# Feed-forward phase: the third layernorm's transposes moved from the tensor engine and PSUM to 32x32 vector-engine transposes, with an earlier norm schedule

A Trainium2 kernel in raw Bass, reviewed for correctness before it was run.

## The reference

~~~python
import numpy as np
import jax
import jax.numpy as jnp
def _softmax(x, axis=-1):
    return jax.nn.softmax(x, axis=axis)
def _gelu(x):
    return jax.nn.gelu(x, approximate=True)
def _silu(x):
    return jax.nn.silu(x)
def _sigmoid(x):
    return jax.nn.sigmoid(x)
def _layernorm(x, axis=-1, eps=1e-05):
    m = jnp.mean(x, axis=axis, keepdims=True)
    v = jnp.var(x, axis=axis, keepdims=True)
    return (x - m) / jnp.sqrt(v + eps)
def _scatter_add(tgt, idx, src, axis=0):
    return tgt.at[idx].add(src)
def _segment_sum(src, seg, n):
    return jax.ops.segment_sum(src, seg, n)
kernel_name = 'mk_decoder_preln_d1_seqx_r2_945b1c'
def setup_inputs(seed: int=0):
    np.random.seed(seed)
    _w = jnp.asarray
    def _rec_inputs():
        import jax
        import jax.numpy as jnp
        _rk = jax.random.key(seed)
        x = -0.0002928 + 1 * jax.random.normal(jax.random.fold_in(_rk, 1), (4, 1024, 512), jnp.float32)
        _lenS = 1024 - jax.random.randint(jax.random.fold_in(_rk, 7), (4,), 0, max(1, 1024 // 4) + 1, jnp.int32)
        _lenS2 = 64 - jax.random.randint(jax.random.fold_in(_rk, 8), (4,), 0, max(1, 64 // 4) + 1, jnp.int32)
        _ctx_1024P = jax.random.normal(jax.random.fold_in(_rk, 11), (4, 16, 512), jnp.float32)
        _ctx_1024c = jax.random.dirichlet(jax.random.fold_in(_rk, 511), 0.3 * jnp.ones((16,), jnp.float32), (4, 64))
        _ctx_1024t = jnp.einsum('bsk,bkd->bsd', _ctx_1024c, _ctx_1024P)
        _ctx_1024t = _ctx_1024t * jax.lax.rsqrt(jnp.mean(jnp.square(_ctx_1024t)) + 1e-12) * 0.953939
        ctx_1024 = -1.39393e-06 + 0.999914 * (_ctx_1024t + 0.3 * jax.random.normal(jax.random.fold_in(_rk, 611), (4, 64, 512), jnp.float32))
        _validS = jnp.arange(1024)[None, :] < _lenS[:, None]
        _validS2 = jnp.arange(64)[None, :] < _lenS2[:, None]
        _causal = jnp.tril(jnp.ones((1024, 1024), dtype=bool))
        mask_Bx1xSxS2_ik1 = jnp.where(jnp.broadcast_to(_validS2[:, None, None, :], (4, 1, 1024, 64)), 1, 0).astype(jnp.int32)
        return (x, ctx_1024, mask_Bx1xSxS2_ik1)
    x, ctx_1024, mask_Bx1xSxS2_ik1 = _rec_inputs()
    def _L0_attn_setup():
        import jax, jax.numpy as jnp
        import numpy as np
        B, S, E, H, BS = (4, 2048, 512, 512, 128)
        key = jax.random.key(seed)
        k1, k2, k3, k4 = jax.random.split(key, 4)
        x = jax.random.normal(k1, (B, S, E), dtype=jnp.float32)
        W_qkv = jax.random.normal(k2, (E, 3 * H), dtype=jnp.float32) * E ** (-0.5)
        W_out = jax.random.normal(k3, (H, H), dtype=jnp.float32) * H ** (-0.5)
        b_out = jax.random.normal(k4, (H,), dtype=jnp.float32) * 0.01
        return {'x': x, 'W_qkv': W_qkv, 'W_out': W_out, 'b_out': b_out}
    _L0_attn_all = _L0_attn_setup()
    _L0_attn_in = {k: v for k, v in _L0_attn_all.items() if k in ('W_qkv', 'W_out', 'b_out')}
    del _L0_attn_all
    def _L0_xattn_setup():
        import jax, jax.numpy as jnp
        import numpy as np
        HIDDEN = 512
        HEADS = 16
        HEAD_DIM = HIDDEN // HEADS
        SCALE = HEAD_DIM ** (-0.5)
        NEG_INF = -1000000000.0
        def _split_heads(x):
            B, S, _ = x.shape
            return x.reshape(B, S, HEADS, HEAD_DIM).transpose(0, 2, 1, 3)
        key = jax.random.key(seed)
        ks = jax.random.split(key, 12)
        B, Sq, Sk = (2, 1024, 1024)
        inp = {'query': jax.random.normal(ks[0], (B, Sq, HIDDEN), jnp.float32), 'key': jax.random.normal(ks[1], (B, Sk, HIDDEN), jnp.float32), 'value': jax.random.normal(ks[2], (B, Sk, HIDDEN), jnp.float32), 'mask': jax.random.randint(ks[3], (B, 1, Sq, Sk), 0, 2, jnp.int32), 'Wq': jax.random.normal(ks[4], (HIDDEN, HIDDEN), jnp.float32) * 0.02, 'bq': jax.random.normal(ks[5], (HIDDEN,), jnp.float32) * 0.02, 'Wk': jax.random.normal(ks[6], (HIDDEN, HIDDEN), jnp.float32) * 0.02, 'bk': jax.random.normal(ks[7], (HIDDEN,), jnp.float32) * 0.02, 'Wv': jax.random.normal(ks[8], (HIDDEN, HIDDEN), jnp.float32) * 0.02, 'bv': jax.random.normal(ks[9], (HIDDEN,), jnp.float32) * 0.02, 'Wo': jax.random.normal(ks[10], (HIDDEN, HIDDEN), jnp.float32) * 0.02}
        return inp
    _L0_xattn_all = _L0_xattn_setup()
    _L0_xattn_in = {k: v for k, v in _L0_xattn_all.items() if k in ('Wq', 'bq', 'Wk', 'bk', 'Wv', 'bv', 'Wo')}
    del _L0_xattn_all
    def _L0_ffn_setup():
        import jax, jax.numpy as jnp
        import numpy as np
        N_EMBD = 512
        N_STATE = 2048
        key = jax.random.key(seed)
        k_x, k_w1, k_b1, k_w2, k_b2 = jax.random.split(key, 5)
        x = jax.random.normal(k_x, (4, 1024, N_EMBD), dtype=jnp.float32)
        w1 = jax.random.normal(k_w1, (N_EMBD, N_STATE), dtype=jnp.float32) * (1.0 / np.sqrt(N_EMBD))
        b1 = jax.random.normal(k_b1, (N_STATE,), dtype=jnp.float32) * 0.02
        w2 = jax.random.normal(k_w2, (N_STATE, N_EMBD), dtype=jnp.float32) * (1.0 / np.sqrt(N_STATE))
        b2 = jax.random.normal(k_b2, (N_EMBD,), dtype=jnp.float32) * 0.02
        return {'x': x, 'w1': w1, 'b1': b1, 'w2': w2, 'b2': b2}
    _L0_ffn_all = _L0_ffn_setup()
    _L0_ffn_in = {k: v for k, v in _L0_ffn_all.items() if k in ('w1', 'b1', 'w2', 'b2')}
    del _L0_ffn_all
    return {'x': x, 'ctx_1024': ctx_1024, 'mask_Bx1xSxS2_ik1': mask_Bx1xSxS2_ik1, 'L0_attn_W_qkv': _L0_attn_in['W_qkv'], 'L0_attn_W_out': _L0_attn_in['W_out'], 'L0_attn_b_out': _L0_attn_in['b_out'], 'L0_xattn_Wq': _L0_xattn_in['Wq'], 'L0_xattn_bq': _L0_xattn_in['bq'], 'L0_xattn_Wk': _L0_xattn_in['Wk'], 'L0_xattn_bk': _L0_xattn_in['bk'], 'L0_xattn_Wv': _L0_xattn_in['Wv'], 'L0_xattn_bv': _L0_xattn_in['bv'], 'L0_xattn_Wo': _L0_xattn_in['Wo'], 'L0_ffn_w1': _L0_ffn_in['w1'], 'L0_ffn_b1': _L0_ffn_in['b1'], 'L0_ffn_w2': _L0_ffn_in['w2'], 'L0_ffn_b2': _L0_ffn_in['b2']}
def reference(x, ctx_1024, mask_Bx1xSxS2_ik1, L0_attn_W_qkv, L0_attn_W_out, L0_attn_b_out, L0_xattn_Wq, L0_xattn_bq, L0_xattn_Wk, L0_xattn_bk, L0_xattn_Wv, L0_xattn_bv, L0_xattn_Wo, L0_ffn_w1, L0_ffn_b1, L0_ffn_w2, L0_ffn_b2):
    import jax
    import jax.numpy as jnp
    def _L0_attn_ref(x, W_qkv, W_out, b_out):
        import jax, jax.numpy as jnp
        import numpy as np
        B, S, E, H, BS = (4, 2048, 512, 512, 128)
        b, s, e = x.shape
        h = W_out.shape[1]
        nb = s // BS
        qkv = x @ W_qkv
        q, k, v = jnp.split(qkv, 3, axis=-1)
        def blk(t):
            return t.reshape(b, nb, BS, h)
        scale = h ** (-0.5)
        scores = jnp.einsum('bnqd,bnkd->bnqk', blk(q), blk(k)) * scale
        causal = jnp.tril(jnp.ones((BS, BS), dtype=bool))
        scores = jnp.where(causal, scores, -jnp.inf)
        scores = scores - jnp.max(scores, axis=-1, keepdims=True)
        p = jnp.exp(scores)
        p = p / (jnp.sum(p, axis=-1, keepdims=True) + 1e-06)
        out = jnp.einsum('bnqk,bnkd->bnqd', p, blk(v)).reshape(b, s, h)
        return out @ W_out.T + b_out
    def _L0_xattn_ref(query, key, value, mask, Wq, bq, Wk, bk, Wv, bv, Wo):
        import jax, jax.numpy as jnp
        import numpy as np
        HIDDEN = 512
        HEADS = 16
        HEAD_DIM = HIDDEN // HEADS
        SCALE = HEAD_DIM ** (-0.5)
        NEG_INF = -1000000000.0
        def _split_heads(x):
            B, S, _ = x.shape
            return x.reshape(B, S, HEADS, HEAD_DIM).transpose(0, 2, 1, 3)
        B, Sq, _ = query.shape
        q = _split_heads(query @ Wq.T + bq)
        k = _split_heads(key @ Wk.T + bk)
        v = _split_heads(value @ Wv.T + bv)
        scores = jnp.einsum('bhqd,bhkd->bhqk', q, k) * SCALE
        scores = jnp.where(mask == 0, NEG_INF, scores)
        attn = jax.nn.silu(scores)
        out = jnp.einsum('bhqk,bhkd->bhqd', attn, v)
        out = out.transpose(0, 2, 1, 3).reshape(B, Sq, HIDDEN)
        return out @ Wo.T
    def _L0_ffn_ref(x, w1, b1, w2, b2):
        import jax, jax.numpy as jnp
        import numpy as np
        N_EMBD = 512
        N_STATE = 2048
        h = jax.nn.gelu(jnp.einsum('bse,eh->bsh', x, w1) + b1, approximate=False)
        return jnp.einsum('bsh,he->bse', h, w2) + b2
    x = x + _L0_attn_ref(_layernorm(x, axis=-1), L0_attn_W_qkv, L0_attn_W_out, L0_attn_b_out)
    x = x + _L0_xattn_ref(_layernorm(x, axis=-1), ctx_1024, ctx_1024, mask_Bx1xSxS2_ik1, L0_xattn_Wq, L0_xattn_bq, L0_xattn_Wk, L0_xattn_bk, L0_xattn_Wv, L0_xattn_bv, L0_xattn_Wo)
    x = x + _L0_ffn_ref(_layernorm(x, axis=-1), L0_ffn_w1, L0_ffn_b1, L0_ffn_w2, L0_ffn_b2)
    return x
_drawn_inputs = setup_inputs
def setup_inputs(seed=0):
    import zlib
    import numpy as np
    out = dict(_drawn_inputs(seed))
    spreads = {}
    factors = {'L0_attn_b_out': 6.182, 'L0_xattn_bq': 3.485, 'L0_ffn_b1': 5.32, 'L0_ffn_b2': 3.717}
    for name, (base, spread) in spreads.items():
        noise = np.random.default_rng([zlib.crc32(name.encode()), seed]).standard_normal(out[name].shape)
        drawn = base * np.exp(spread * noise) if base else spread * noise
        out[name] = jnp.asarray(drawn.astype(out[name].dtype))
    for name, factor in factors.items():
        out[name] = (out[name] * factor).astype(out[name].dtype)
    return out
~~~

## The kernel before

This version passed the check below.

Parts that the change does not touch are left out, as marked.

~~~python
import concourse.bass as bass
from concourse import mybir
from contextlib import ExitStack
P = 128
BATCH, SEQ, E = 4, 1024, 512
EC = E // P
TILE = 512
NB = TILE // P
TILES = BATCH * SEQ // TILE
TILES_PER_BATCH = SEQ // TILE
KEYS = 64
HEADS, HEAD_DIM = 16, 32
PAIRS = HEADS // 2
HEADS_PER_CHUNK = P // HEAD_DIM
FF = 2048
FC = FF // P
LN_EPS = 1e-5
DEN_EPS = 1e-6
SELF_SCALE = float(E) ** -0.5
CROSS_SCALE = float(HEAD_DIM) ** -0.5
MASKED = -3.0e38
WARM_UP = 9
STAGES = 3
VALUE_BANK = (1, 2, 3, 4)
SELF_BANK = (0, 7)
KEY_BANK = (3, 4)
SCORE_BANK = (0, 1, 2, 3, 5, 6, 7, 0)
OUT_BANK = (3, 4, 5, 1)
BLOCK_BANK = (6, 7, 0, 2)
PROJ_BANK = (3, 4, 5, 1)
LAST_SCORE_BANK = (0, 1, 2, 3, 5, 6, 7, 4)
LAST_OUT_BANK = (0, 1, 5, 6)
LAST_PROJ_BANK = (2, 3, 0, 1)
FIRST_BANK = (4, 5, 6, 7)
LN3_BANK = (7, 5, 6, 4)
def decoder_layer_program(nc, x, ctxT, mask, wqkvT, woutT, b_out, xwqT, bq, xwkT, bk, xwvT, bv, xwoT,
                          w1, b1, w2, b2, out):
    fp32, fp32r, i32 = mybir.dt.float32, mybir.dt.float32r, mybir.dt.int32
    ALU, ACT, AX = mybir.AluOpType, mybir.ActivationFunctionType, mybir.AxisListType
    def product(pe, out_ap, lhs, rhs, start, stop):
        pe.matmul(out_ap, lhs[1], rhs[0], start=start, stop=False)
        pe.matmul(out_ap, lhs[0], rhs[1], start=False, stop=False)
        return pe.matmul(out_ap, lhs[0], rhs[0], start=False, stop=stop)
    def f(ap):
        return ap.bitcast(fp32)
    def cols(n, width=P):
        return slice(n * width, (n + 1) * width)
    x_blocks = x.rearrange("b (n p) e -> (b n) p e", p=P)
    out_blocks = out.rearrange("b (n p) e -> (b n) p e", p=P)
    x2_dram = nc.dram_tensor("x2_dram", (TILES * NB, P, E), fp32).ap()
    keys_dram = nc.dram_tensor("keys_dram", (BATCH, P, EC * KEYS), fp32).ap()
    values_dram = nc.dram_tensor("values_dram", (BATCH, P, E), fp32).ap()
    whole = ExitStack()
    with whole:
        def names(stack):
            def sb(name, shape, dt=fp32):
                return stack.enter_context(nc.sbuf_tensor(name, shape, dt))
            def pair(name, shape):
                return sb(name + "_hi", shape, fp32r), sb(name + "_lo", shape, fp32r)
            def sem(name):
                return stack.enter_context(nc.semaphore(name))
            return sb, pair, sem
        def at(hl, *index):
            return tuple(part[(slice(None),) + index] for part in hl)
        sb, pair, sem = names(whole)
        bank = [whole.enter_context(nc.psum_tensor(f"bank{i}", [P, TILE], fp32)) for i in range(8)]
        ident = sb("ident", [P, P])
        resid = sb("resid", [P, 2, NB, E])
        zn = sb("zn", [P, NB, E])
        zT_parts = sb("zT", [P, 2, EC, TILE], fp32r)
        zT = zT_parts[:, 0, :, :], zT_parts[:, 1, :, :]
        w1_raw = sb("w1_raw", [P, STAGES, EC, P])
        w2_raw = sb("w2_raw", [P, STAGES, E])
        w1_parts = sb("w1_parts", [P, FC, 2, EC, P], fp32r)
        stats, stats1 = sb("stats", [P, NB, 6]), sb("stats1", [P, NB, 6])
        mv1, mv2, mv3 = sb("mv1", [P, NB, 2]), sb("mv2", [P, NB, 2]), sb("mv3", [P, NB, 2])
# ... lines 77 to 85 left out
        ln1, ln2, ln3 = (tuple(sem(f"{n}_{what}") for what in ("stats", "mv", "ve", "rstd", "ready"))
                         for n in ("ln1", "ln2", "ln3"))
        z1_ready, z2_ready, z3_ready = ln1[4], ln2[4], ln3[4]
        z1T_done, z1T_hi, z1T_lo = sem("z1T_done"), sem("z1T_hi"), sem("z1T_lo")
        z2T_done, z2T_hi, z2T_lo = sem("z2T_done"), sem("z2T_hi"), sem("z2T_lo")
        z3T_done, z3T_hi, z3T_lo = sem("z3T_done"), sem("z3T_hi"), sem("z3T_lo")
        filled = sem("filled")
        def chunks(ap):
            return ap.rearrange("p (c t) -> p c t", c=EC)
        def norm_stats(dve, rows_of, mv, ln, t):
            for i in range(NB):
                dve.bn_stats(stats[:, i, :], rows_of(i)).then_inc(ln[0], 1)
            dve.wait_ge(ln[0], NB * t)
            dve.nop(nofuse=True)
            for i in range(NB):
                dve.bn_aggr(mv[:, i, :], stats[:, i, :]).then_inc(ln[1], 1)
        def norm_rstd(pool, mv, ve, rstd, ln, t):
            pool.wait_ge(ln[1], NB * (t + 1))
            pool.nop(nofuse=True)
            pool.tensor_scalar(ve[:, :], mv[:, :, 1], LN_EPS, None, ALU.add).then_inc(ln[2], 1)
            pool.wait_ge(ln[2], t + 1)
            pool.tensor_tensor(rstd[:, :], ve[:, :], minus_half[:, :], ALU.pow).then_inc(ln[3], 1)
        def norm_rows(dve, rows_of, mv, rstd, ln, t):
            dve.wait_ge(ln[3], t + 1)
            for i in range(NB):
                dve.tensor_scalar(zn[:, i, :], rows_of(i), mv[:, i, 0:1], rstd[:, i:i + 1],
                                  ALU.subtract, ALU.mult).then_inc(ln[4], 1)
        def transposed_rows(pe, ready, t, i, to_bank, done):
            pe.wait_ge(ready, NB * t + i + 1)
            for c in range(EC):
                last = pe.transpose(bank[to_bank][:, cols(c)], zn[:, i, cols(c)], ident[:, :])
            last.then_inc(done, 1)
        def transpose_high(act, i, from_bank, done, made, t):
            act.wait_ge(done, NB * t + i + 1)
            act.activation(zT[0][:, :, cols(i)], chunks(bank[from_bank][:, :]), ACT.Copy).then_inc(made, 1)
        def transpose_low(dve, i, from_bank, hi_made, made, t):
            dve.wait_ge(hi_made, NB * t + i + 1)
            dve.tensor_tensor(zT[1][:, :, cols(i)], chunks(bank[from_bank][:, :]), f(zT[0][:, :, cols(i)]),
                              ALU.subtract).then_inc(made, 1)
        def transposed_chunks(pe, t, first_bank):
            pe.wait_ge(z1_ready, NB * (t + 1))
            for c in range(EC):
                for i in range(NB):
                    last = pe.transpose(bank[first_bank + c][:, cols(i)], zn[:, i, cols(c)], ident[:, :])
                last.then_inc(z1T_done, 1)
        def chunk_high(act, t, c, first_bank):
            act.wait_ge(z1T_done, EC * t + c + 1)
            act.activation(zT[0][:, c, :], bank[first_bank + c][:, :], ACT.Copy).then_inc(z1T_hi, 1)
        def chunk_low(dve, t, c, first_bank):
            dve.wait_ge(z1T_hi, EC * t + c + 1)
            dve.tensor_tensor(zT[1][:, c, :], bank[first_bank + c][:, :], f(zT[0][:, c, :]), ALU.subtract
                              ).then_inc(z1T_lo, 1)
        def load_ff_weights(sp, c):
            s = c % STAGES
            sp.dma_start(w1_raw[:, s, :, :], w1[:, cols(c)].rearrange("(c p) n -> p c n", p=P)
                         ).then_inc(w1_loaded[s], 16)
            sp.dma_start(w2_raw[:, s, :], w2[cols(c), :]).then_inc(w2_loaded[s], 16)
        def w1_chunk(c, *k):
            return tuple(w1_parts[(slice(None), c, s) + k] for s in range(2))
        def w1_high(act, c):
            act.wait_ge(w1_loaded[c % STAGES], 16 * (c // STAGES + 1))
            act.activation(w1_chunk(c)[0], w1_raw[:, c % STAGES, :, :], ACT.Copy).then_inc(w1_hi, 1)
        def w1_low(dve, c):
            dve.wait_ge(w1_hi, c + 1)
# ... lines 150 to 154 left out
        with layer:
# ... lines 156 to 176 left out
            RAWS = 2 * NB
# ... lines 178 to 188 left out
            with setup:
                sb, pair, sem = names(setup)
                PARTS = 8
# ... lines 192 to 201 left out
                CHUNKS = [wqkvT[h * E + c * P:h * E + (c + 1) * P, :] for c in range(EC) for h in (0, 1)]
# ... lines 203 to 205 left out
                WO_CHUNK = len(CHUNKS) - EC
                WVO_CHUNK, VALUES_CHUNK = 2 * EC, 4 * EC
                SETUP_ONLY = 5 * EC
                TARGET = [at(part, n % PARTS) for n in range(SETUP_ONLY)]
                TARGET += [at(w, c) for w in (wk, wq, wo) for c in range(EC)]
                with nc.Block() as block:
# ... lines 212 to 228 left out
                    def _(act):
                        def split_high(n):
                            act.wait_ge(raw_loaded[n % RAWS], 16 * (n // RAWS + 1))
                            if PARTS <= n < SETUP_ONLY:
                                act.wait_ge(part_used, (n - PARTS) // 2 + 1)
                            act.activation(TARGET[n][0], raw(n), ACT.Copy).then_inc(split_hi, 1)
                        def evacuate_high(hl, banks, done, made):
                            act.wait_ge(done, 1)
                            for m in range(EC):
                                act.activation(hl[0][:, m, :], bank[banks + m][:, :], ACT.Copy).then_inc(made, 1)
                        for n in range(8):
                            split_high(n)
# ... lines 241 to 255 left out
                    def _(dve):
# ... lines 257 to 260 left out
                        def evacuate_low(hl, banks, hi, made):
                            for m in range(EC):
                                dve.wait_ge(hi, m + 1)
                                dve.tensor_tensor(hl[1][:, m, :], bank[banks + m][:, :], f(hl[0][:, m, :]),
                                                  ALU.subtract).then_inc(made, 1)
                        for n in range(8):
                            split_low(n)
                        for d in range(2):
                            dve.wait_ge(ctx_hi, d + 1)
                            dve.tensor_tensor(ctx2[1][:, :, :, d, :], ctx_raw[:, :, :, :],
                                              f(ctx2[0][:, :, :, d, :]), ALU.subtract).then_inc(ctx_lo, 1)
                        for n in range(8, 12):
                            split_low(n)
# ... lines 274 to 307 left out
                    def _(pe):
                        def fold(first_chunk, banks, done):
                            for c in range(EC):
                                n = first_chunk + 2 * c
                                pe.wait_ge(split_lo, n + 2)
                                for m in range(EC):
                                    last = product(pe, bank[banks + m][:, :], at(part, n % PARTS, cols(m)),
                                                   at(part, (n + 1) % PARTS), c == 0, c == EC - 1)
                                last.then_inc(part_used if c < EC - 1 else done, 1)
                                if c == EC - 1:
                                    pe.wait_ge(done, 1)
# ... lines 319 to 338 left out
            with both:
                sb, pair, sem = names(both)
                yv = pair("yv", [P, EC, TILE])
                HALVES = cols(0, P // 2), cols(1, P // 2)
# ... lines 343 to 365 left out
                BLOCKS, SECOND = [], []
# ... lines 367 to 394 left out
                with nc.Block() as block:
# ... lines 396 to 442 left out
                    def _(pool):
                        def silu_low(b, j):
                            pool.wait_ge(attn_full, PAIRS * b + j + 1)
                            pool.tensor_tensor(attn[1][:, j % 4, :], act_in[:, j % 3, :], f(attn[0][:, j % 4, :]),
                                               ALU.subtract).then_inc(attn_lo, 1)
                        def step(a, b, par):
                            if b is not None:
# ... lines 450 to 459 left out
                            else:
                                for c in range(EC):
                                    pool.tensor_tensor(wo[1][:, c, :], raw(WO_CHUNK + c), f(wo[0][:, c, :]),
                                                       ALU.subtract).then_inc(wo_lo, 1)
                            norm_rstd(pool, mv2, ve2, rstd2, ln2, a)
                        def last_step(b):
# ... lines 466 to 470 left out
                    def _(act):
                        def y_high(a, m):
                            act.wait_ge(y_done, EC * a + m + 1)
                            act.activation(yv[0][:, m, :], bank[4 + m][:, :], ACT.Copy).then_inc(y_hi, 1)
                        def v_high(a, i):
                            act.wait_ge(v_done, NB * a + i + 1)
                            act.activation(yv[0][:, i, :], bank[VALUE_BANK[i]][:, :], ACT.Copy).then_inc(v_hi, 1)
                        def o_high(b, m, banks=OUT_BANK):
                            act.wait_ge(o_done, EC * b + m + 1)
                            act.activation(qo[0][:, m, :], bank[banks[m]][:, :], ACT.Copy).then_inc(o_hi, 1)
                        def silu(b, j):
                            act.wait_ge(s2_masked, PAIRS * b + j + 1)
# ... lines 483 to 485 left out
                        def keys_high(b):
                            act.wait_ge(kv_loaded, 32 * (b + 1))
                            for hi, source in SECOND + [(hi, source) for (hi, _), source in BLOCKS]:
                                act.activation(hi, source, ACT.Copy).then_inc(kv_hi, 1)
                        def q_high(b, m):
                            act.wait_ge(q_done, EC * b + m + 1)
# ... lines 492 to 494 left out
                        def step(a, b, par):
# ... lines 496 to 520 left out
                            act.wait_ge(pT_done, a + 1)
                            act.activation(probT[0][:, :], bank[1][:, :], ACT.Copy).then_inc(pT_hi, 1)
                            if b is not None:
                                silu(b, 6)
# ... lines 525 to 561 left out
                    def _(dve):
                        def low(hl, m, from_bank, hi_made, made, value):
                            dve.wait_ge(hi_made, value)
                            dve.tensor_tensor(hl[1][:, m, :], bank[from_bank][:, :], f(hl[0][:, m, :]),
                                              ALU.subtract).then_inc(made, 1)
                        def v_low(a, i):
                            low(yv, i, VALUE_BANK[i], v_hi, v_lo, NB * a + i + 1)
                        def o_low(b, m, banks=OUT_BANK):
                            low(qo, m, banks[m], o_hi, o_lo, EC * b + m + 1)
                        def q_low(b, m):
                            for n, r in enumerate(HALVES):
                                dve.wait_ge(q_hi, 2 * (EC * b + m) + n + 1)
                                dve.scalar_tensor_tensor(qo[n][HALVES[1 - n], m, :], bank[m][r, :],
                                                         bq_col[r, m:m + 1], f(qo[n][r, m, :]), ALU.add,
                                                         ALU.subtract).then_inc(q_lo, 1)
                        def mask_scores(b, j, banks=SCORE_BANK):
                            dve.wait_ge(s2_done, PAIRS * b + j + 1)
# ... lines 579 to 588 left out
                        def start_step(b, mv, rstd, ln, t):
# ... lines 590 to 596 left out
                            for rows in (first(b), not first(b)):
# ... lines 598 to 600 left out
                                else:
                                    dve.wait_ge(kv_hi, len(SECOND + BLOCKS) * (b + 1))
                                    for (hi, lo), source in BLOCKS:
                                        dve.tensor_tensor(lo, source, f(hi), ALU.subtract).then_inc(kv_ready, 1)
                        def step(a, b, par):
                            if b is not None:
# ... lines 607 to 625 left out
                            dve.wait_ge(s1_masked, NB * (a + 1))
                            dve.reduce_max(nmax[:, :], prob[:, :, :], AX.X, negate=True).then_inc(s1_max, 1)
                            dve.wait_ge(s1_max, a + 1)
                            dve.tensor_scalar(nbias[:, :], nmax[:, :], SELF_SCALE, None, ALU.mult
# ... lines 630 to 710 left out
                    def _(pe):
# ... lines 712 to 717 left out
                        def cross_scores(m, banks=SCORE_BANK):
# ... lines 719 to 721 left out
                            for n in range(2):
                                pe.matmul(bank[banks[2 * m + n]][:, :], kb_hi[:, 2 * m + n, :], qo[n][:, m, :],
                                          start=False, stop=True).then_inc(s2_done, 1)
                        def cross_output(b, m, banks=OUT_BANK):
                            pe.wait_ge(attn_lo, PAIRS * b + 2 * m + 2)
# ... lines 727 to 742 left out
                        def step(a, b, par):
# ... lines 744 to 750 left out
                            for m, c in [(m, 0) for m in range(EC)] + [(m, c) for m in range(EC)
                                                                       for c in range(1, EC)]:
                                if c == 0:
                                    pe.wait_ge(z1T_lo, EC * a + m + 1)
                                last = product(pe, bank[4 + m][:, :], at(wqk, c, cols(m)), at(zT, c),
                                               c == 0, c == EC - 1)
                                if c == EC - 1:
# ... lines 758 to 762 left out
                            for i in range(NB):
                                for c in range(EC):
                                    pe.matmul(self_scores(i, slice(None)), yv[0][:, c, cols(i)],
                                              zT_parts[:, :, c, cols(i)], start=c == 0, stop=False)
                                    last = pe.matmul(self_scores(i, 1), yv[1][:, c, cols(i)],
                                                     zT[0][:, c, cols(i)], start=False, stop=c == EC - 1)
                                if i % 2 == 1:
                                    last.then_inc(s1_done, 1)
                            value_rows(1)
                            if b is not None:
# ... lines 773 to 776 left out
                                cross_scores(3)
                            else:
                                value_rows(2)
                                value_rows(3)
                            pe.wait_ge(prob_ready, NB * (a + 1))
                            pe.wait_ge(v_lo, NB * a + 1)
                            for i in range(NB):
                                last = pe.transpose(bank[1][:, cols(i)], prob[:, i, :], ident[:, :])
                            last.then_inc(pT_done, 1)
                            if b is not None:
# ... lines 787 to 792 left out
                            for i in range(NB):
                                pe.wait_ge(v_lo, NB * a + max(i, 1) + 1)
                                product(pe, bank[BLOCK_BANK[i]][:, :], at(probT, cols(i)), at(yv, i), True, True
                                        ).then_inc(pv_done, 1)
                            if b is not None:
# ... lines 798 to 801 left out
                                for i in range(3):
                                    for c in range(EC):
                                        if i == 0:
                                            pe.wait_ge(o_lo, EC * b + c + 1)
                                        output_share(i, c)
                            else:
                                for m in range(EC):
                                    for c in range(EC):
                                        last = product(pe, key_chunk(m), at(wk, c, cols(m)),
                                                       at(ctx2, c, slice(None), 0), c == 0, c == EC - 1)
                                    if m % 2 == 1:
# ... lines 813 to 818 left out
                        def last_step(b):
                            queries(b, range(3))
                            pe.wait_ge(kv_ready, len(BLOCKS) * (b + 1))
                            pe.wait_ge(q_lo, 2 * (EC * b + 2))
                            cross_scores(0, LAST_SCORE_BANK)
                            queries(b, [3])
                            for i in range(NB):
                                transposed_rows(pe, z3_ready, 0, i, FIRST_BANK[i], z3T_done)
                            pe.wait_ge(q_lo, 2 * (EC * b + 4))
                            cross_scores(1, LAST_SCORE_BANK)
                            cross_output(b, 0, LAST_OUT_BANK)
                            pe.wait_ge(z3T_lo, 3)
                            cross_scores(2, LAST_SCORE_BANK)
                            pe.wait_ge(z3T_lo, 4)
                            cross_scores(3, LAST_SCORE_BANK)
                            pe.wait_ge(s2_masked, PAIRS * b + 4)
                            pe.wait_ge(o_lo, EC * b + 1)
                            output_share(0, 0, LAST_PROJ_BANK)
                            output_share(1, 0, LAST_PROJ_BANK)
                            cross_output(b, 1, LAST_OUT_BANK)
                            output_share(2, 0, LAST_PROJ_BANK)
                            pe.wait_ge(o_lo, EC * b + 2)
                            for i in range(3):
                                output_share(i, 1, LAST_PROJ_BANK)
                            output_share(3, 0, LAST_PROJ_BANK)
                            output_share(3, 1, LAST_PROJ_BANK)
                            cross_output(b, 2, LAST_OUT_BANK)
                            cross_output(b, 3, LAST_OUT_BANK)
                            for c in (2, 3):
                                pe.wait_ge(o_lo, EC * b + c + 1)
                                for i in range(NB):
                                    output_share(i, c, LAST_PROJ_BANK)
                        pipeline(pe, step, last_step)
        feed = ExitStack()
        with feed:
            sb, pair, sem = names(feed)
            w2p = pair("w2p", [P, FC, E])
            b1_col = sb("b1_col", [P, FC])
            b2_row = sb("b2_row", [P, E])
            hid = pair("hid", [P, 4, TILE])
            gelu_out = sb("gelu_out", [P, 2, TILE])
            out_stored = [sem(f"out_stored{i}") for i in range(NB)]
            b_loaded, x2_biased = sem("b_loaded"), sem("x2_biased")
            w2_hi, w2_lo = sem("w2_hi"), sem("w2_lo")
            up_done, hid_full, hid_lo, out_ready = sem("up_done"), sem("hid_full"), sem("hid_lo"), sem("out_ready")
            down_done, rows_done = sem("down_done"), sem("rows_done")
            DOWNS = FC - 1
            def feed_tiles(engine, step):
                step(0, True, 0)
                with engine.Fori(0, (TILES - 2) // 2) as n:
                    for u in range(2):
                        step(2 * n + u + 1, True, 1 - u)
                step(TILES - 1, False, 1)
            def splits_weights(t):
                return isinstance(t, int) and t == 0
            with nc.Block() as block:
                @block.sync
                def _(sp):
                    def step(t, more, par):
                        if splits_weights(t):
                            sp.dma_start(b1_col[:, :], b1).then_inc(b_loaded, 16)
                            sp.dma_start(b2_row[:, :], b2.partition_broadcast(P)).then_inc(b_loaded, 16)
                            for i in range(NB):
                                sp.dma_start(x2_dram[(TILES - 1) * NB + i, :, :], resid[:, (TILES - 1) % 2, i, :]
                                             ).then_inc(x2_stored[i], 16)
                            for i in range(NB):
                                sp.wait_ge(x2_stored[i], 16 * TILES)
                                load_x2(sp, 0, 0, i)
                            for c in range(STAGES, FC):
                                sp.wait_ge(w1_lo, c - STAGES + 1)
                                sp.wait_ge(w2_lo, c - STAGES + 1)
                                load_ff_weights(sp, c)
                                if c == 6:
                                    sp.wait_ge(x2_biased, NB)
                                    for i in range(NB):
                                        load_x2(sp, 1, 1, i)
                        elif more:
                            for i in range(NB):
                                sp.wait_ge(out_stored[i], 16 * t)
                                load_x2(sp, t + 1, 1 - par, i)
                        for i in range(NB):
                            sp.wait_ge(out_ready, NB * t + i + 1)
                            sp.dma_start(out_blocks[t * NB + i, :, :], resid[:, par, i, :]
                                         ).then_inc(out_stored[i], 16)
                    feed_tiles(sp, step)
                    for i in range(NB):
                        sp.wait_ge(out_stored[i], 16 * TILES)
                @block.gpsimd
                def _(pool):
                    def add_bias(t, slot):
                        pool.wait_ge(z3_ready, NB * (t + 1))
                        if splits_weights(t):
                            for i in range(NB):
                                pool.wait_ge(x2_loaded[i], 16)
                        for i in range(NB):
                            pool.tensor_tensor(resid[:, slot, i, :], resid[:, slot, i, :], b2_row[:, :], ALU.add
                                               ).then_inc(x2_biased, 1)
                    def split_w2(c):
                        s = c % STAGES
                        pool.wait_ge(w2_loaded[s], 16 * (c // STAGES + 1))
                        pool.tensor_copy(w2p[0][:, c, :], w2_raw[:, s, :]).then_inc(w2_hi, 1)
                        pool.wait_ge(w2_hi, c + 1)
                        pool.tensor_tensor(w2p[1][:, c, :], w2_raw[:, s, :], f(w2p[0][:, c, :]), ALU.subtract
                                           ).then_inc(w2_lo, 1)
                    def step(t, more, par):
                        if splits_weights(t):
                            for c in range(FC):
                                split_w2(c)
                                if c == 3:
                                    add_bias(0, 0)
                        if more:
                            norm_rstd(pool, mv3, ve3, rstd3, ln3, t + 1)
                            add_bias(t + 1, 1 - par)
                    pool.wait_ge(b_loaded, 32)
                    feed_tiles(pool, step)
                @block.scalar
                def _(act):
                    def step(t, more, par):
                        for c in range(FC):
                            if splits_weights(t) and c + 2 < FC:
                                w1_high(act, c + 2)
                            act.wait_ge(up_done, FC * t + c + 1)
                            if c >= 4:
                                act.wait_ge(down_done, DOWNS * t + c - 3)
                            act.activation(hid[0][:, c % 4, :], bank[4 + c % 3][:, :], ACT.Gelu,
                                           bias=b1_col[:, c:c + 1])
                            if c >= 2:
                                act.wait_ge(hid_lo, FC * t + c - 1)
                            act.activation(gelu_out[:, c % 2, :], bank[4 + c % 3][:, :], ACT.Gelu,
                                           bias=b1_col[:, c:c + 1]).then_inc(hid_full, 1)
                        if more:
                            for i in range(NB):
                                transpose_high(act, i, LN3_BANK[i], z3T_done, z3T_hi, t + 1)
                    act.wait_ge(b_loaded, 32)
                    feed_tiles(act, step)
                @block.vector
                def _(dve):
                    def step(t, more, par):
                        for c in range(FC):
                            if splits_weights(t) and c + 2 < FC:
                                w1_low(dve, c + 2)
                            if c == 8 and more:
                                for i in range(NB):
                                    dve.wait_ge(x2_loaded[i], 16 * (t + 2))
                                dve.nop(nofuse=True)
                                norm_stats(dve, lambda i: resid[:, 1 - par, i, :], mv3, ln3, t + 1)
                            if c == 12 and more:
                                dve.wait_ge(z3T_done, NB * (t + 1))
                                norm_rows(dve, lambda i: resid[:, 1 - par, i, :], mv3, rstd3, ln3, t + 1)
                            dve.wait_ge(hid_full, FC * t + c + 1)
                            dve.tensor_tensor(hid[1][:, c % 4, :], gelu_out[:, c % 2, :], f(hid[0][:, c % 4, :]),
                                              ALU.subtract).then_inc(hid_lo, 1)
                        if more:
                            for i in range(NB):
                                transpose_low(dve, i, LN3_BANK[i], z3T_hi, z3T_lo, t + 1)
                        dve.wait_ge(x2_biased, NB * (t + 1))
                        for i in range(NB):
                            dve.wait_ge(rows_done, NB * t + i + 1)
                            dve.tensor_tensor(resid[:, par, i, :], bank[i][:, :], resid[:, par, i, :], ALU.add
                                              ).then_inc(out_ready, 1)
                    feed_tiles(dve, step)
                @block.tensor
                def _(pe):
                    def up(t, c):
                        if splits_weights(t):
                            pe.wait_ge(w1_lo, c + 1)
                        if c >= 3:
                            pe.wait_ge(hid_full, FC * t + c - 2)
                        for k in range(EC):
                            last = product(pe, bank[4 + c % 3][:, :], w1_chunk(c, k), at(zT, k),
                                           k == 0, k == EC - 1)
                        last.then_inc(up_done, 1)
                    def down(t, c):
                        if splits_weights(t):
                            pe.wait_ge(w2_lo, c + 1)
                        pe.wait_ge(hid_lo, FC * t + c + 1)
                        if c == 0 and not splits_weights(t):
                            pe.wait_ge(out_ready, NB * t)
                        for i in range(NB):
                            last = product(pe, bank[i][:, :], at(hid, c % 4, cols(i)), at(w2p, c),
                                           c == 0, c == FC - 1)
                            if c == FC - 1:
                                last.then_inc(rows_done, 1)
                        if c < FC - 1:
                            last.then_inc(down_done, 1)
                    def next_rows(t, i):
                        transposed_rows(pe, z3_ready, t + 1, i, LN3_BANK[i], z3T_done)
                    def step(t, more, par):
                        pe.wait_ge(z3T_lo, NB * (t + 1))
                        for c in range(FC):
                            up(t, c)
                            if c >= 2:
                                down(t, c - 2)
                        if more:
                            next_rows(t, 0)
                            pe.wait_ge(hid_full, FC * t + FC - 2)
                            next_rows(t, 1)
                            pe.wait_ge(hid_full, FC * t + FC - 1)
                            next_rows(t, 2)
                        down(t, FC - 2)
                        if more:
                            pe.wait_ge(hid_full, FC * (t + 1))
                            next_rows(t, 3)
                        down(t, FC - 1)
                    feed_tiles(pe, step)
def kernel(x, ctx_1024, mask_Bx1xSxS2_ik1, L0_attn_W_qkv, L0_attn_W_out, L0_attn_b_out, L0_xattn_Wq, L0_xattn_bq,
           L0_xattn_Wk, L0_xattn_bk, L0_xattn_Wv, L0_xattn_bv, L0_xattn_Wo, L0_ffn_w1, L0_ffn_b1, L0_ffn_w2,
           L0_ffn_b2):
    import numpy as np
    import concourse.bacc as bacc
    from concourse.bass_utils import run_bass_kernel_spmd
    def columns(v):
        return np.asarray(v).reshape(-1, P).T
    mask_tiles = np.asarray(mask_Bx1xSxS2_ik1).reshape(TILES, TILE, KEYS).transpose(0, 2, 1)
    laid_out = {
        "x": x, "ctxT": np.asarray(ctx_1024).transpose(2, 0, 1), "mask": mask_tiles,
        "wqkvT": np.asarray(L0_attn_W_qkv).T, "woutT": np.asarray(L0_attn_W_out).T, "b_out": L0_attn_b_out,
        "xwqT": np.asarray(L0_xattn_Wq).T, "bq": columns(L0_xattn_bq),
        "xwkT": np.asarray(L0_xattn_Wk).T, "bk": columns(L0_xattn_bk),
        "xwvT": np.asarray(L0_xattn_Wv).T, "bv": L0_xattn_bv, "xwoT": np.asarray(L0_xattn_Wo).T,
        "w1": L0_ffn_w1, "b1": columns(L0_ffn_b1), "w2": L0_ffn_w2, "b2": L0_ffn_b2,
    }
    nc = bacc.Bacc("TRN2", target_bir_lowering=False, num_devices=1)
    arrays, args = {}, []
    for name, value in laid_out.items():
        a = np.ascontiguousarray(value)
        arrays[f"in_{name}"] = a
        args.append(nc.dram_tensor(f"in_{name}", a.shape, mybir.dt.from_np(a.dtype), kind="ExternalInput").ap())
    args.append(nc.dram_tensor("out_dram", (BATCH, SEQ, E), mybir.dt.float32, kind="ExternalOutput").ap())
    decoder_layer_program(nc, *args)
    result = run_bass_kernel_spmd(nc, [arrays], core_ids=[0])
    return result.results[0]["out_dram"]
~~~

## The change

In the feed-forward phase, the normalised rows of the next tile are no longer turned by PE transposes through PSUM banks. The vector engine turns them in sixteen 32-partition strips from `zn` into a new SBUF buffer `z3_cols`, two strips per hidden chunk from chunk 8 on. The scalar engine then copies `z3_cols` to the high half of `zT`, and the vector engine subtracts to make the low half. Statistics and row normalisation move to earlier chunks so the turns spread over the second half of the tile, and a smaller DMA scratch makes room for the new buffer.

~~~diff
--- before.py
+++ after.py
@@ -20,8 +20,9 @@
 CROSS_SCALE = float(HEAD_DIM) ** -0.5
 MASKED = -3.0e38
 WARM_UP = 9
 STAGES = 3
+SQUARE = 32
 VALUE_BANK = (1, 2, 3, 4)
 SELF_BANK = (0, 7)
 KEY_BANK = (3, 4)
 SCORE_BANK = (0, 1, 2, 3, 5, 6, 7, 0)
@@ -31,9 +32,8 @@
 LAST_SCORE_BANK = (0, 1, 2, 3, 5, 6, 7, 4)
 LAST_OUT_BANK = (0, 1, 5, 6)
 LAST_PROJ_BANK = (2, 3, 0, 1)
 FIRST_BANK = (4, 5, 6, 7)
-LN3_BANK = (7, 5, 6, 4)
 def decoder_layer_program(nc, x, ctxT, mask, wqkvT, woutT, b_out, xwqT, bq, xwkT, bk, xwvT, bv, xwoT,
                           w1, b1, w2, b2, out):
     fp32, fp32r, i32 = mybir.dt.float32, mybir.dt.float32r, mybir.dt.int32
     ALU, ACT, AX = mybir.AluOpType, mybir.ActivationFunctionType, mybir.AxisListType
@@ -856,14 +856,24 @@
             b1_col = sb("b1_col", [P, FC])
             b2_row = sb("b2_row", [P, E])
             hid = pair("hid", [P, 4, TILE])
             gelu_out = sb("gelu_out", [P, 2, TILE])
+            z3_cols = sb("z3_cols", [P, EC, TILE])
             out_stored = [sem(f"out_stored{i}") for i in range(NB)]
             b_loaded, x2_biased = sem("b_loaded"), sem("x2_biased")
             w2_hi, w2_lo = sem("w2_hi"), sem("w2_lo")
             up_done, hid_full, hid_lo, out_ready = sem("up_done"), sem("hid_full"), sem("hid_lo"), sem("out_ready")
             down_done, rows_done = sem("down_done"), sem("rows_done")
+            z3_turned = sem("z3_turned")
             DOWNS = FC - 1
+            QUADS = P // SQUARE
+            TURNS = QUADS * QUADS
+            FIRST_TURN, TURNS_AT_ONCE = 8, 2
+            def squares(n):
+                row, col = divmod(n, QUADS)
+                taken = zn[cols(row, SQUARE), :, :].rearrange("p i (c q f) -> p i c q f", c=EC, q=QUADS)
+                put = z3_cols[cols(col, SQUARE), :, :].rearrange("p c (i q t) -> p i c q t", i=NB, q=QUADS)
+                return put[:, :, :, row, :], taken[:, :, :, col, :]
             def feed_tiles(engine, step):
                 step(0, True, 0)
                 with engine.Fori(0, (TILES - 2) // 2) as n:
                     for u in range(2):
@@ -946,32 +956,43 @@
                                 act.wait_ge(hid_lo, FC * t + c - 1)
                             act.activation(gelu_out[:, c % 2, :], bank[4 + c % 3][:, :], ACT.Gelu,
                                            bias=b1_col[:, c:c + 1]).then_inc(hid_full, 1)
                         if more:
-                            for i in range(NB):
-                                transpose_high(act, i, LN3_BANK[i], z3T_done, z3T_hi, t + 1)
+                            act.wait_ge(z3_turned, TURNS * (t + 1))
+                            for c in range(EC):
+                                act.activation(zT[0][:, c, :], z3_cols[:, c, :], ACT.Copy).then_inc(z3T_hi, 1)
                     act.wait_ge(b_loaded, 32)
                     feed_tiles(act, step)
                 @block.vector
                 def _(dve):
                     def step(t, more, par):
                         for c in range(FC):
                             if splits_weights(t) and c + 2 < FC:
                                 w1_low(dve, c + 2)
-                            if c == 8 and more:
+                            if c == (6 if splits_weights(t) else 4) and more:
                                 for i in range(NB):
                                     dve.wait_ge(x2_loaded[i], 16 * (t + 2))
                                 dve.nop(nofuse=True)
                                 norm_stats(dve, lambda i: resid[:, 1 - par, i, :], mv3, ln3, t + 1)
-                            if c == 12 and more:
-                                dve.wait_ge(z3T_done, NB * (t + 1))
+                            if c == FIRST_TURN and more:
+                                if splits_weights(t):
+                                    dve.wait_ge(z3T_done, NB)
                                 norm_rows(dve, lambda i: resid[:, 1 - par, i, :], mv3, rstd3, ln3, t + 1)
+                                dve.wait_ge(z3_ready, NB * (t + 2))
+                                dve.wait_ge(z3T_hi, NB * (t + 1))
+                                dve.nop(nofuse=True)
+                            if c >= FIRST_TURN and more:
+                                for n in range(TURNS_AT_ONCE):
+                                    dve.transpose(*squares(TURNS_AT_ONCE * (c - FIRST_TURN) + n)
+                                                  ).then_inc(z3_turned, 1)
                             dve.wait_ge(hid_full, FC * t + c + 1)
                             dve.tensor_tensor(hid[1][:, c % 4, :], gelu_out[:, c % 2, :], f(hid[0][:, c % 4, :]),
                                               ALU.subtract).then_inc(hid_lo, 1)
                         if more:
-                            for i in range(NB):
-                                transpose_low(dve, i, LN3_BANK[i], z3T_hi, z3T_lo, t + 1)
+                            for c in range(EC):
+                                dve.wait_ge(z3T_hi, EC * (t + 1) + c + 1)
+                                dve.tensor_tensor(zT[1][:, c, :], z3_cols[:, c, :], f(zT[0][:, c, :]), ALU.subtract
+                                                  ).then_inc(z3T_lo, 1)
                         dve.wait_ge(x2_biased, NB * (t + 1))
                         for i in range(NB):
                             dve.wait_ge(rows_done, NB * t + i + 1)
                             dve.tensor_tensor(resid[:, par, i, :], bank[i][:, :], resid[:, par, i, :], ALU.add
@@ -1000,26 +1021,15 @@
                             if c == FC - 1:
                                 last.then_inc(rows_done, 1)
                         if c < FC - 1:
                             last.then_inc(down_done, 1)
-                    def next_rows(t, i):
-                        transposed_rows(pe, z3_ready, t + 1, i, LN3_BANK[i], z3T_done)
                     def step(t, more, par):
                         pe.wait_ge(z3T_lo, NB * (t + 1))
                         for c in range(FC):
                             up(t, c)
                             if c >= 2:
                                 down(t, c - 2)
-                        if more:
-                            next_rows(t, 0)
-                            pe.wait_ge(hid_full, FC * t + FC - 2)
-                            next_rows(t, 1)
-                            pe.wait_ge(hid_full, FC * t + FC - 1)
-                            next_rows(t, 2)
                         down(t, FC - 2)
-                        if more:
-                            pe.wait_ge(hid_full, FC * (t + 1))
-                            next_rows(t, 3)
                         down(t, FC - 1)
                     feed_tiles(pe, step)
 def kernel(x, ctx_1024, mask_Bx1xSxS2_ik1, L0_attn_W_qkv, L0_attn_W_out, L0_attn_b_out, L0_xattn_Wq, L0_xattn_bq,
            L0_xattn_Wk, L0_xattn_bk, L0_xattn_Wv, L0_xattn_bv, L0_xattn_Wo, L0_ffn_w1, L0_ffn_b1, L0_ffn_w2,
@@ -1037,9 +1047,9 @@
         "xwkT": np.asarray(L0_xattn_Wk).T, "bk": columns(L0_xattn_bk),
         "xwvT": np.asarray(L0_xattn_Wv).T, "bv": L0_xattn_bv, "xwoT": np.asarray(L0_xattn_Wo).T,
         "w1": L0_ffn_w1, "b1": columns(L0_ffn_b1), "w2": L0_ffn_w2, "b2": L0_ffn_b2,
     }
-    nc = bacc.Bacc("TRN2", target_bir_lowering=False, num_devices=1)
+    nc = bacc.Bacc("TRN2", target_bir_lowering=False, num_devices=1, dynamic_dma_scratch_size=4096)
     arrays, args = {}, []
     for name, value in laid_out.items():
         a = np.ascontiguousarray(value)
         arrays[f"in_{name}"] = a
~~~

## The check

The check is the build for the chip, then a run in the instruction-level simulator with its race detector on. The run must end, and the outputs must be finite and agree with the reference within bounds. The ways it can end:

A. it passes
B. a data race: two accesses to the same memory (SBUF, PSUM or DRAM) that nothing orders, a PSUM bank conflict among them
C. a semaphore race: a wait that different increments can meet, or an increment or clear that is not ordered with a wait and can change what the wait sees
D. deadlock or hang: instructions wait on each other for ever, whether the build finds the cycle, the simulator stops, or the run times out
E. NaN or inf turns up in an output or on the way
F. wrong values: finite, but they differ from the reference by more than the check allows
G. a read of memory that was never written or still holds another tile's data, or an access out of bounds
H. the build refuses the kernel: no space, an operand or instruction that the hardware rules do not allow, or a check of the builder such as low-precision accumulation
I. the chip stops the program with an error

## The review, before the run

**Layout of the turn.** `squares(n)` gives two `[32, 4, 4, 32]` views. Each (i, c) block sends `zn[32*row+p, i, 128*c+32*col+f]` to `z3_cols[32*col+f, c, 128*i+32*row+p]`. That is exactly `zT`'s layout: features on partitions, tokens along the free axis. The Trainium skill's VectorE page says the engine transposes 32x32 blocks only, and the sixteen (row, col) pairs cover the rest. Whether the builder accepts fp32 with a four-dimensional strided output is not visible, so a small doubt stays there.

**Space.** `z3_cols` takes 4·512·4 = 8 KiB per partition. `dynamic_dma_scratch_size=4096` gives back 12 KiB if the default is the 16 KiB the skill's SBUF page names. The feed block issues its DMAs from `sp`.

**`zn`.** The first overwrite waits for the earlier PE reads with `dve.wait_ge(z3T_done, NB)`. Later overwrites follow the vector engine's own transposes, which the `z3_turned` and `z3T_hi` chain has already completed. The read after write is closed by `dve.wait_ge(z3_ready, NB * (t + 2))`: 4 from tile 0 plus 4 per step.

**`z3_cols`.** ACT waits for `TURNS * (t + 1)`, and DVE makes 8·2 = 16 increments per step. Reuse waits for `z3T_hi >= NB * (t + 1)`, which is the previous step's four copies. DVE's own earlier reads are ordered before the writes by a chain of waits: `z3T_lo` to PE, `up_done` to ACT, and `hid_full` back to DVE before c = 8 of the next step.

**`zT`.** ACT overwrites the high half only after waiting for `up_done` to reach `FC * (t + 1)`, so every `up` of the tile has finished. The low half follows `z3T_hi`. PE's wait `z3T_lo >= NB * (t + 1)` matches four increments per tile.

**PSUM.** Removing `next_rows` only removes uses of banks 4 to 7. The `up` and `down` banks keep their old ordering.

**x2 loads.** In step 0, SP issues tile 1's loads right after weight chunk 6. DVE's statistics at c = 6 come after `w1_low(8)`, whose chunk is loaded later than those x2 loads, so this wait can be met. In later steps the loads need only the previous tile's `out_stored`, so c = 4 is also safe.

**Step 0, the norm at `FIRST_TURN = 8`.** This place deserves the least trust. `norm_rows` starts with `dve.wait_ge(ln[3], t + 1)`. It is called with tile 1, so it needs `ln3_rstd >= 2`; tile 0 gave 1.

The second increment comes from Pool's `norm_rstd(pool, mv3, ve3, rstd3, ln3, t + 1)`. In step 0, Pool's program places that after `split_w2(c)` for all sixteen chunks.

`split_w2(14)` waits for `w2_loaded[2] >= 80`, the fifth load in that slot. SP issues it at c = 14, behind `sp.wait_ge(w1_lo, c - STAGES + 1)`, which is `w1_lo >= 12`.

DVE makes `w1_lo`. Chunks 0 and 1 precede this phase, and each trip does `w1_low(dve, c + 2)`. When DVE reaches the norm at c = 8 it has finished chunks 0 to 10, so `w1_lo` is 11. Chunk 11 would be split at c = 9, behind the wait.

The cycle is therefore closed:
- DVE at c = 8 waits for Pool's `norm_rstd`.
- Pool waits in `split_w2(14)` for SP's load.
- SP waits at c = 14 for `w1_lo` 12, which DVE makes at c = 9.

The other engines cannot break it. PE stops in `down(0, 8)` at `hid_lo >= 9`. ACT stops at c = 10 on the same value. Both need DVE's subtract for c = 8.

The previous version ran the norm at c = 12, where `w1_lo` is already 15. SP's last requirement is 13 for chunk 15, so Pool could drain its splits first. The change moved DVE's wait to c = 8 and left Pool's order and SP's three-slot ring as they were. The statistics got a special case for step 0, but the norm did not. Nothing here depends on timing, since every wait involved is fixed by program order.

**Numerics.** The high/low split is the same arithmetic on the same values. The source is SBUF instead of PSUM.

Chances: A 3%, B 2%, C 1%, D 88%, E 0.5%, F 1%, G 0.5%, H 4%, I 0%.
Forecast: D

## The result

The version deadlocked.

~~~text
DeadlockException: Deadlock detected!
simulate(): machine quiescent with 39 timeline(s) still parked — deadlock:
  core 0 I-3999: parked on SemWait { wait: SyncWait { sync_type: semaphore, id: 116, ant_name: Some("w1_lo"), wait_mode: sem_ge_imm, wait_value: Some(12), wait_reg: None }, receive_overhead_ns: 0 }
  core 0 I-4222: parked on SemWait { wait: SyncWait { sync_type: semaphore, id: 119, ant_name: Some("w2_loaded2"), wait_mode: sem_ge_imm, wait_value: Some(80), wait_reg: None }, receive_overhead_ns: 35 }
  core 0 I-4224: parked on DeviceAcquire { device: Engine { engine: Pool, component: WAIT_STAGE }, role: OTHER, parts: DeviceParts { mask: 65535, mode: 0 } }
  core 0 I-4226: parked on DeviceAcquire { device: Engine { engine: Pool, component: WAIT_STAGE }, role: OTHER, parts: DeviceParts { mask: 65535, mode: 0 } }
  core 0 I-4228: parked on DeviceAcquire { device: Engine { engine: Pool, component: WAIT_STAGE }, role: OTHER, parts: DeviceParts { mask: 65535, mode: 0 } }
  core 0 I-4230: parked on DeviceAcquire { device: Engine { engine: Pool, component: WAIT_STAGE }, role: OTHER, parts: DeviceParts { mask: 65535, mode: 0 } }
  core 0 I-4349: parked on SemWait { wait: SyncWait { sync_type: semaphore, id: 221, ant_name: Some("hid_lo"), wait_mode: sem_ge_imm, wait_value: Some(9), wait_reg: None }, receive_overhead_ns: 8 }
  core 0 I-4351: parked on DeviceAcquire { device: Engine { engine: Activation, component: WAIT_STAGE }, role: OTHER, parts: DeviceParts { mask: 65535, mode: 0 } }
  core 0 I-4353: parked on DeviceAcquire { device: Engine { engine: Activation, component: WAIT_STAGE }, role: OTHER, parts: DeviceParts { mask: 65535, mode: 0 } }
  core 0 I-4808: parked on SemWait { wait: SyncWait { sync_type: semaphore, id: 133, ant_name: Some("ln3_rstd"), wait_mode: sem_ge_imm, wait_value: Some(2), wait_reg: None }, receive_overhead_ns: 7 }
  core 0 I-4809: parked on DeviceAcquire { device: Engine { engine: DVE, component: WAIT_STAGE }, role: OTHER, parts: DeviceParts { mask: 65535, mode: 0 } }
  core 0 I-4810: parked on DeviceAcquire { device: Engine { engine: DVE, component: WAIT_STAGE }, role: OTHER, parts: DeviceParts { mask: 65535, mode: 0 } }
  core 0 I-4811: parked on DeviceAcquire { device: Engine { engine: DVE, component: WAIT_STAGE }, role: OTHER, parts: DeviceParts { mask: 65535, mode: 0 } }
  core 0 I-4814: parked on DeviceAcquire { device: Engine { engine: DVE, component: WAIT_STAGE }, role: OTHER, parts: DeviceParts { mask: 65535, mode: 0 } }
[cut]
~~~

## The repair

A later version passed the same check. Against the failing version:

~~~diff
--- before.py
+++ after.py
@@ -930,20 +930,23 @@
                         pool.wait_ge(w2_hi, c + 1)
                         pool.tensor_tensor(w2p[1][:, c, :], w2_raw[:, s, :], f(w2p[0][:, c, :]), ALU.subtract
                                            ).then_inc(w2_lo, 1)
                     def step(t, more, par):
                         if splits_weights(t):
                             for c in range(FC):
                                 split_w2(c)
                                 if c == 3:
                                     add_bias(0, 0)
+                                if c == FIRST_TURN:
+                                    norm_rstd(pool, mv3, ve3, rstd3, ln3, 1)
+                        elif more:
+                            norm_rstd(pool, mv3, ve3, rstd3, ln3, t + 1)
                         if more:
-                            norm_rstd(pool, mv3, ve3, rstd3, ln3, t + 1)
                             add_bias(t + 1, 1 - par)
                     pool.wait_ge(b_loaded, 32)
                     feed_tiles(pool, step)
                 @block.scalar
                 def _(act):
                     def step(t, more, par):
                         for c in range(FC):
                             if splits_weights(t) and c + 2 < FC:
                                 w1_high(act, c + 2)
~~~

## Why

The fault is a cycle among three engines in step 0. Each wait is fixed by program order.

**DVE.** The change moved the norm to `if c == FIRST_TURN and more:`, with `FIRST_TURN` 8. There `norm_rows` begins with `dve.wait_ge(ln[3], t + 1)`. Called with tile 1, that is `ln3_rstd >= 2`, and tile 0 gave one increment. In the same step `w1_low(dve, c + 2)` comes earlier in each trip. At c = 8 chunks 2 to 10 are split here, and chunks 0 and 1 before, so `w1_lo` is 11. The twelfth increment, from `w1_low(11)`, stands at c = 9, after this wait.

**Pool.** Its step 0 runs `for c in range(FC):` over `split_w2(c)`, and only afterwards `norm_rstd(pool, mv3, ve3, rstd3, ln3, t + 1)`, which makes the second `ln3_rstd`. `split_w2(14)` stands before it. That split uses slot 14 % 3 = 2 and waits for 16·(14 // 3 + 1) = 80 on `w2_loaded2`.

**SP.** `load_ff_weights(sp, 14)` raises that semaphore to 80. Before it in code order stands `sp.wait_ge(w1_lo, c - STAGES + 1)`, which is 12 at c = 14.

So DVE waits for Pool, Pool for SP, and SP for DVE. The dump shows all three: `ln3_rstd` at 2, `w2_loaded2` at 80 and `w1_lo` at 12. PE's `up(0, 11)` also waits for `w1_lo` 12, but PE stops earlier, in `down(0, 8)`. I-3999 also numbers below the Pool entries, which fits the sync block.

The `hid_lo` 9 entry is a result. ACT at c = 10 needs DVE's ninth subtract, which follows the norm at c = 8. The `WAIT_STAGE` lines shown are instructions queued behind these waits.

The earlier version ran the norm at c = 12, where `w1_lo` is 15. SP's largest demand is 13, for chunk 15, so Pool could finish its splits.

**The repair.** The lines that remove the fault are `if c == FIRST_TURN:` and `norm_rstd(pool, mv3, ve3, rstd3, ln3, 1)` inside Pool's split loop. After `split_w2(8)` Pool waits for `ln3_mv` 8, which DVE makes at c = 6.

DVE gets there without further help from Pool. `w1_low(8)` needs SP's chunk 8, which needs `w2_lo` 6, and Pool has made 9. SP's loads of tile 1's rows need `x2_biased` 4, which `add_bias(0, 0)` gave after chunk 3. This is a cure: the edge from `split_w2(14)` to the norm is gone.

The `elif more:` keeps one `norm_rstd` per tile. Without it step 0 would run a second one and the count would drift. The `add_bias(t + 1, 1 - par)` call stays last, and its own wait on `z3_ready` keeps it after the norm's reads of `resid`, which it overwrites.

By the same count, any place after `split_w2(5)` up to after `split_w2(13)` would do (not run). With Pool's order unchanged, a norm at c = 10 would also escape, since `w1_lo` is then 13. At c = 9 SP would still stop at chunk 15. Starting at 10 leaves six trips, too few for sixteen turns at two per trip (not run).

`squares`, `z3_cols`, `dve.transpose`, ACT's new copies and `dynamic_dma_scratch_size=4096` took no part. The repair leaves them alone and passes.

The dump is cut, so PE's stop is read from the code. The dump shows only that `w1_lo` was below 12. The exact 11 is a count, and it takes the splits of chunks 0 and 1 to have been made in lines left out.

## On a chip

Yes, by the code: the three waits form a cycle in program order whatever the timing, so the engines would stop there and the run would end in a timeout (not run on a chip). The Trainium skill's page on debugging hangs lists unsatisfiable semaphore waits among the causes of a kernel hang.

## The review in hindsight

The review was right, and the decisive step was to follow `ln[3]` across to Pool instead of stopping at a matching count. There it saw that "Pool's program places that after `split_w2(c)` for all sixteen chunks". It then put numbers on the ring: `w2_loaded[2] >= 80`, `w1_lo >= 12`, and 11 available at c = 8. All three of its values fit the dump: `ln3_rstd` 2, `w2_loaded2` 80, `w1_lo` 12.

It also checked that ACT and PE could not break the cycle, and why the norm at c = 12 had been safe. The doubt it kept about the transpose's strided fp32 output is closed by the repaired version, which passed with those lines unchanged.

One thing was left unsaid: PE's `up(0, 11)` waits for the same `w1_lo` 12. PE's earlier stop in `down(0, 8)`, and the number I-3999 below the Pool entries, show that the value in the dump belongs to SP.

## What to carry to other kernels

When a wait moves earlier in one engine's program, find the instruction that meets it and list everything that stands before it on its own engine. Follow each of those waits back to the moved one with numbers, above all through a ring of few slots whose refills need progress from the engine that now waits. Do this for the first trip on its own if it carries extra work such as weight splitting: increments and waits can agree in total and still be in an order that cannot run.
